# A change to a kernel

A Trainium2 kernel in Tile. Each change is traced through the code before it is run; then its result is given, and at the end why.

## The inputs

The reference program's inputs, by name, type and shape:

~~~text
x: float32 [4, 32, 32, 384]
L0_conv_w_q: float32 [384, 384]
L0_conv_b_q: float32 [384]
L0_conv_w_off0: float32 [3, 3, 64, 384]
L0_conv_b_off0: float32 [384]
L0_conv_ln_g: float32 [384]
L0_conv_ln_b: float32 [384]
L0_conv_w_offp: float32 [64, 2]
L0_conv_w_k: float32 [384, 384]
L0_conv_b_k: float32 [384]
L0_conv_w_v: float32 [384, 384]
L0_conv_b_v: float32 [384]
L0_conv_w_out: float32 [384, 384]
L0_conv_b_out: float32 [384]
L0_conv_rpe: float32 [63, 63, 6]
L1_conv_Wqkv: float32 [384, 1152]
L1_conv_Wg: float32 [384, 384]
L1_conv_bg: float32 [384]
L1_conv_Wconv: float32 [3, 3, 1, 384]
L1_conv_bconv: float32 [384]
L1_conv_Wproj: float32 [384, 384]
L1_conv_sim_alpha: float32 [1]
L1_conv_sim_beta: float32 [1]
L1_conv_group_gamma: float32 [1]
L3_conv_Wv: float32 [384, 384]
L3_conv_bv: float32 [384]
L3_conv_Wa: float32 [384, 81]
L3_conv_ba: float32 [81]
~~~

## The kernel

This version passes the check below. Parts that the changes do not touch are left out, as marked.

~~~python
from contextlib import ExitStack, contextmanager
import numpy as np
import concourse.bass as bass
import concourse.tile as tile
from concourse import mybir
from concourse.masks import make_identity
F32 = mybir.dt.float32
I32 = mybir.dt.int32
AF = mybir.ActivationFunctionType
ALU = mybir.AluOpType
AX = mybir.AxisListType
PSUM = bass.MemoryType.PSUM
DRAM = bass.MemoryType.DRAM
P = 128
NB, HW, C = 4, 32, 384
N = HW * HW
KC = C // P
NJ = N // P
G, GC = 6, 64
NH1, HD1 = 12, 32
M1 = N // 4
PW = HW + 2
NWIN = HW
WIN = HW // 2 + 2
TAB = NWIN + WIN - 1
UP = 2 * TAB - 1
WROW = HW + 4
NSTRIP = HW // 2
STRIP = UP * WROW
SLOTS = N + HW + 2
ROWP = 385
C_BQ, C_BOFF, C_BK, C_BOUT, C_BG, C_BCONV, C_WCONV = range(7)
NCOL = 6 + 9
R_LNG, R_LNB, R_BV0, R_BV3 = 0, C, 2 * C, 3 * C
R_BA = 4 * C
R_WOFFP = R_BA + 81
R_SCAL = R_WOFFP + 2 * GC
NROW = R_SCAL + 3
DURING = (0, 4, 3)
EARLY = (12, 0, 14, 8, 8)
TRUNK_STEPS, FRONT_STEPS, LEAD = 1109.0, (714.0, 714.0, 714.0), 0.1
def bc(ap, axis, n):
    u = ap.unsqueeze(axis)
    shape = list(u.shape)
    shape[axis] = n
    return u.broadcast_to(shape)
class Net:
    def __init__(self, ctx, tc, a):
        self.tc, self.nc, self.a = tc, tc.nc, a
        nc = self.nc
        pool = lambda name, bufs, **kw: ctx.enter_context(
            tc.tile_pool(name=name, bufs=bufs, **kw)
# ... lines 53 to 63 left out
    def nm(self, base):
        self.n += 1
        return f"{base}_{self.n}"
    def ct(self, shape, name, dt=F32):
        return self.const.tile(shape, dt, tag=name, name=name)
    def big(self):
        return self.ps2.tile([P, N], F32, tag="big", name=self.nm("big"))
    def bank(self):
        return self.ps1.tile([P, 512], F32, tag="bank", name=self.nm("bank"))
    def consts(self):
        nc, a = self.nc, self.a
        self.ident = self.ct([P, P], "ident")
        make_identity(nc, self.ident)
        self.ones = self.ct([P, P], "ones")
        nc.gpsimd.memset(self.ones, 1.0)
        self.eps = self.ct([P, 2], "eps")
        for i, v in enumerate((1e-5, 1e-3)):
            nc.gpsimd.memset(self.eps[:, i : i + 1], v)
        self.cols = self.ct([P, KC, NCOL], "cols")
        nc.sync.dma_start(self.cols, a["cols"].rearrange("(k p) v -> p k v", p=P))
    def more_consts(self):
        nc, a = self.nc, self.a
        self.rows = self.ct([P, NROW], "rows")
        nc.sync.dma_start(self.rows, a["rows"].partition_broadcast(P))
        self.boff = self.ct([P, KC, 2], "boff")
        src = a["cols"].rearrange("(k g c) v -> g c k v", g=2, c=GC)
# ... lines 90 to 121 left out
    def col(self, i, k):
        return self.cols[:, k, i : i + 1]
    def windows(self):
        nc, a = self.nc, self.a
        v = nc.vector
        self.steps = half = self.dram.tile([G, UP, UP], F32, tag="half", name="half")
        self.strips = self.dram.tile([G * NSTRIP * STRIP, 1], F32, tag="strips", name="strips")
        with self.tc.tile_pool(name="tabs", bufs=1) as tp:
            t0 = tp.tile([TAB, G, TAB], F32, tag="t0", name="t0")
            t1 = tp.tile([TAB, G, TAB], F32, tag="t1", name="t1")
# ... lines 132 to 136 left out
            for i, (t, m) in enumerate(((t0, TAB), (t1, n))):
                u = tp.tile([TAB, G, UP], F32, tag=f"u{i}", name=f"u{i}")
# ... lines 139 to 154 left out
    def cut(self):
        dst = self.strips.rearrange("(g s r c) o -> g s r (c o)", g=G, s=NSTRIP, c=WROW)
        for g in range(G):
            row = self.steps[g]
            src = bass.AP(row.tensor, row.offset, [[4, NSTRIP], [UP, UP], [1, WROW]])
            self.nc.sync.dma_start(dst[g], src)
    def scratch(self):
        self.pairs = []
        for i in range(2):
            t = self.dram.tile([G * SLOTS, 2 * GC], F32, tag=f"pairs{i}", name=f"pairs{i}")
            self.pairs.append(t)
        dram = lambda name, shape: self.dram.tile(shape, F32, tag=name, name=name)
        self.x0 = [dram(f"x0_{i}", [C, N]) for i in range(2)]
        self.x1 = [dram(f"x1_{i}", [C, N]) for i in range(2)]
        self.qd, self.kd, self.xgd, self.yd = (dram(n, [C, N]) for n in ("qd", "kd", "xgd", "yd"))
# ... lines 170 to 175 left out
        self.den = [dram(f"den{h}", [1, N]) for h in range(G)]
        self.rden = [dram(f"rden{h}", [1, N]) for h in range(G)]
        self.lse = [dram(f"lse{p}", [2, N]) for p in range(NH1 // 2)]
        self.skew = [
            self.dram.tile([NJ, P * ROWP], F32, tag=f"skew{i}", name=f"skew{i}")
            for i in range(2)
        ]
    def borders(self):
        nc = self.nc
        zero = self.ct([P, GC], "zero")
        nc.gpsimd.memset(zero, 0.0)
        top, tail = HW + 1, SLOTS - N - 1
        for t in self.pairs:
            v = t.rearrange("(g s) (y c) -> s g y c", g=G, y=2)
            for first, last, y in (
                (0, top, 0), (top + N, SLOTS, 0), (0, 1, 1), (1 + N, SLOTS, 1)
            ):
                nc.sync.dma_start(v[first:last, :, y, :], bc(zero[0 : last - first], 1, G))
    def weights(self, name, lo=0):
        t = self.wts.tile([P, KC, C], F32, tag="w", name=self.nm("w"))
        src = self.a[name][:, lo : lo + C].rearrange("(k p) d -> p k d", p=P)
        self.nc.sync.dma_start(t, src)
        return t
    def conv_weights(self, k):
        t = self.wts.tile([P, KC, C], F32, tag="w", name=self.nm("w"))
        flat = t.rearrange("p k d -> p (k d)")
        self.nc.sync.dma_start(flat, self.a["w_off"][k * P : (k + 1) * P, :])
        return flat.rearrange("p (t c) -> p t c", t=9)
    def fetch(self, b):
        pass
    def fetch_w(self, name):
        pass
    def load(self):
        pass
    def layer0(self, b):
        if b == 0:
            for _ in self.front.layer0(b):
                pass
            self.done = self.ahead = 0.0
            self.fronts = (
                w / FRONT_STEPS[i - 1] for i in range(1, NB) for w in self.front.layer0(i)
            )
    def layer1(self, b):
        pass
    def layer2(self):
        pass
    def layer3(self, b, out):
        for w in self.trunk.image(b, out):
            self.done += w / TRUNK_STEPS
            while self.ahead < self.done + LEAD:
                self.ahead += next(self.fronts, 1.0)
        assert self.ahead >= min(b + 1, NB - 1)
class Lane:
    def __init__(self, net, side):
        self.net, self.side = net, side
    def __getattr__(self, name):
        return getattr(self.net, name)
    def wt(self, shape, tag, bufs=1, dt=F32):
        return self.work.tile(shape, dt, tag=tag, name=self.nm(tag), bufs=bufs)
    @contextmanager
    def scope(self, name):
        outer = self.__dict__.get("work")
        with self.tc.tile_pool(name=self.nm(name), bufs=1, side=self.side) as self.work:
            yield
        self.work = outer
    def stats(self, mv, x, k):
        v = self.nc.vector
        st = self.stat.tile([P, 2, 6], F32, tag="gn_st", name=self.nm("gn_st"), bufs=2)
        for h in range(2):
            v.bn_stats(st[:, h, :], x[:, k, h * 512 : (h + 1) * 512])
        v.bn_aggr(mv[:, k, :], st.rearrange("p h s -> p (h s)"))
    def moments(self):
        self.stat = self.work
        return self.wt([P, KC, 2], "gn_mv", 2)
    def norm(self, x, out, mv=None, gmat=None):
        for _ in self.norm_steps(x, out, mv, gmat):
            pass
    def norm_steps(self, x, out, mv=None, gmat=None):
# ... lines 254 to 267 left out
        ps = self.bank()[:, 0 : 2 * KC]
# ... lines 269 to 277 left out
        sums = ps.rearrange("p (k o) -> p k o", o=2)
# ... lines 279 to 286 left out
        nc.scalar.activation(rstd, rstd, AF.Sqrt, bias=self.eps[:, 0:1])
        yield from (None,) * 4
        nc.vector.reciprocal(rstd, rstd)
        for k in range(KC):
# ... lines 291 to 301 left out
            )
    def dense_t(self, w, src, ko, lo=0, kis=range(KC), ps=None):
        nc = self.nc
        if ps is None:
# ... lines 306 to 319 left out
        return ps
    def dense_n(self, src, w, j, lo=0, n=C):
        nc = self.nc
        ps = self.bank()
        for ki in range(KC):
            nc.tensor.matmul(
                ps[:, 0:n],
                src[:, ki, j * P : (j + 1) * P],
                w[:, ki, lo : lo + n],
                start=ki == 0,
                stop=ki == KC - 1,
            )
        return ps[:, 0:n]
class Front(Lane):
    def layer0(self, b):
        nc, v = self.nc, self.nc.vector
        with self.scope("l0"):
# ... lines 337 to 346 left out
            if b == 0:
                with ExitStack() as stack:
                    room = lambda name: stack.enter_context(
                        self.tc.tile_pool(name=self.nm(name), bufs=1, side="left")
# ... lines 351 to 394 left out
    def positions(self, oall, js, tmp, w4, sidx):
        nc, v = self.nc, self.nc.vector
        NC = len(js) * G
# ... lines 398 to 416 left out
        qi, gt = s("ix_qi", I32), s("ix_gt")
        def floor(out, q, top):
            v.tensor_copy(qi, q)
            v.tensor_copy(out, qi)
            v.tensor_tensor(gt, out, q, ALU.is_gt)
            v.tensor_tensor(out, out, gt, ALU.subtract)
            v.tensor_scalar(out, out, float(top), 0.0, ALU.min, ALU.max)
# ... lines 424 to 429 left out
        def index(out, hi, lo, mul, which):
            v.scalar_tensor_tensor(fi2, hi, float(mul), lo, ALU.mult, ALU.add)
            v.tensor_tensor(fi, fi, bc(self.gofs[:, which, :], 1, len(js)), ALU.add)
            return v.tensor_copy(out, fi2).ins
# ... lines 434 to 436 left out
        one = self.wt([P, 2, NC], "ix_one")
# ... lines 438 to 465 left out
        src = self.a["x"][b].rearrange("(j p) c -> p j c", p=P)
# ... lines 467 to 499 left out
        for _ in self.norm_steps(x, xh, None, gmat):
# ... lines 501 to 528 left out
    def project(self, xh, ko, w):
        ps = self.dense_t(w, xh, ko)
        self.nc.scalar.activation(
            self.qpad[:, ko, 1 : 1 + HW, 1 : 1 + HW],
            ps.rearrange("p (y x) -> p y x", y=HW),
            AF.Identity,
            bias=self.col(C_BQ, ko),
        )
    def convolve(self, oT, k, woff):
        nc, qpad = self.nc, self.qpad
        ps = self.big().rearrange("p (g n) -> p g n", g=2)
# ... lines 540 to 609 left out
        for _ in range(EARLY[0]):
# ... lines 611 to 618 left out
        def gather(j):
            gat = self.wt([P, G, 2, 2 * GC], "gat", 3)
            for g in range(G):
                pin(nc.gpsimd.indirect_dma_start(
                    out=gat[:, g].rearrange("p l c -> p (l c)"),
                    out_offset=None,
                    in_=pairs[:, :],
                    in_offset=bass.IndirectOffsetOnAxis(
                        ap=sidx[:, j * G + g : j * G + g + 1], axis=0
                    ),
                ))
            return gat
# ... lines 631 to 682 left out
        def turn(j, xs):
            ps = self.bank()
            for k in range(KC):
                t = nc.tensor.transpose(
                    ps[:, k * P : (k + 1) * P], xs[:, k * P : (k + 1) * P], self.ident
                )
                if k == 0:
                    pin(t)
            nc.scalar.copy(
                xsT[:, :, j * P : (j + 1) * P],
                ps[:, 0:C].rearrange("p (k n) -> p k n", k=KC),
            )
# ... lines 695 to 699 left out
        def value(j):
            v.tensor_tensor(
                va[:, j, :].rearrange("p (g c) -> p g c", g=G)[:, :, 0:GC],
                self.dense_n(xsT, w, j).rearrange("p (g c) -> p g c", g=G),
                bv.rearrange("p (g c) -> p g c", g=G),
                ALU.add,
            )
# ... lines 707 to 764 left out
    def load_keys(self, h):
        src = self.k0[h * GC : (h + 1) * GC, :].rearrange("c (i u n) -> u c i n", u=2, n=P)
        for u in range(2):
            self.nc.sync.dma_start(
                self.kz[h % 2][u * GC : (u + 1) * GC, :].rearrange("c (i n) -> c i n", n=P),
                src[u],
            )
        other = slice((1 - h % 2) * GC, (2 - h % 2) * GC)
        self.nc.sync.dma_start(self.qs[other, :], self.q0[h * GC : (h + 1) * GC, :])
    def values_of(self, h, j):
        at = h * (GC + 1) - h % 2 * GC
        return self.va[:, j, at : at + P]
    def logits_of(self, h, q, j):
        u, HH = j % 2, HW // 2
        rows = slice(u * GC, (u + 1) * GC)
        if u == h % 2:
            mov = self.qpad[rows, h // 2, 1 + HH * q : 1 + HH * (q + 1), 1 : 1 + HW]
        else:
            mov = self.qs[rows, q * HH * HW : (q + 1) * HH * HW]
        return self.kz[h % 2][rows, j // 2 * P : (j // 2 + 1) * P], mov
    def head0(self, h, q):
# ... lines 786 to 788 left out
        rows = slice(r0, r0 + GC)
        HH, HN = HW // 2, N // 2
# ... lines 791 to 828 left out
        NI = HN // P
        ps = self.bank()
# ... lines 831 to 834 left out
        top = self.wt([P, NI], "top", 2)
# ... lines 836 to 838 left out
        ps = self.bank()
# ... lines 840 to 854 left out
        den = self.sums_of(h, po, logits[0])
        nc.sync.dma_start(self.den[h][:, q * HN : (q + 1) * HN], den)
        yield 3
    def sums_of(self, h, po, to):
        near = slice(32, 64) if h % 2 else slice(64, 65)
        self.nc.scalar.copy(to[near, :], po[near, :])
        o0 = GC - h % 2
        return to[o0 : o0 + 1, :]
    def heads0(self, room):
        nc, v, pin = self.nc, self.nc.vector, self.tc.keep_in_program_order
        f = self.f
        HH, HN = HW // 2, N // 2
        NI = HN // P
        blocks = [(h, q, j) for h in range(G) for q in range(2) for j in range(NJ)]
        n = len(blocks)
        AHEAD, SUB, OUT = 5, 10, 12
        win, z, dg, lg, ps, half, dens, inv = {}, {}, {}, {}, {}, {}, {}, {}
        first, work = room("l0f"), None
        def tile_of(shape, tag, bufs):
            pool = first if tag in ("win", "z", "dg") else work
            return pool.tile(shape, F32, tag=tag, name=self.nm(tag), bufs=bufs)
        def queries(h, q):
            return self.qpad[:, h // 2, 1 + HH * q : 1 + HH * (q + 1), 1 : 1 + HW]
        def rows(h):
            return slice(GC * (h % 2), GC * (h % 2) + GC)
# ... lines 880 to 915 left out
                top = tile_of([P, NI], "top", 2)
# ... lines 917 to 931 left out
        def turn(t):
# ... lines 933 to 999 left out
            if t > 0 and t % NJ == 0 and t <= n:
                top = tile_of([P, NI], "top", 2)
# ... lines 1002 to 1005 left out
                pin(nc.gpsimd.tensor_tensor(
                    diag, bc(self.ident, 1, NI), bc(top, 2, P), ALU.mult
                ))
            if 0 <= t < n:
                m, j = divmod(t, NJ)
                if t % 2 == 0:
                    pin(v.tensor_tensor(lg[t], ps[t], lg[t], ALU.add))
                if j == 0:
                    half[m] = tile_of([P, HN], "rmax", 1)
                else:
                    first = lg[t - 1] if j == 1 else half[m]
                    pin(v.tensor_tensor(half[m], first, ps[t] if t % 2 else lg[t], ALU.max))
                if j == NJ - 1:
                    half[m, "t"] = self.bank()
                    for i in range(NI):
                        cols = slice(i * P, (i + 1) * P)
                        pin(nc.tensor.transpose(half[m, "t"][:, cols], half[m][:, cols], self.ident))
            if t > 1 and t % NJ == 1 and t <= n + 1:
                m = (t - 2) // NJ
                half[m, "b"] = tile_of([P, HN], "tb", 2)
# ... lines 1026 to 1031 left out
            if 0 <= o < n:
# ... lines 1033 to 1038 left out
                ))
            if t > 0 and t % NJ == 0 and t <= n:
                m = (t - 1) // NJ
                half[m, "p"] = self.bank()
                pin(nc.tensor.matmul(
                    half[m, "p"], self.ones, diag.rearrange("p i n -> p (i n)"),
                    start=True, stop=True,
                ))
            o = t - OUT - 1
            if 0 <= o < n and o % NJ == NJ - 1:
                h, q, j = blocks[o]
                po, own = half[o // NJ, "o"], rows(h)
                pin(nc.scalar.copy(
                    queries(h, q)[own], po[own, :].rearrange("p (y x) -> p y x", y=HH)
                ))
                near, o0 = (slice(32, 64), GC - 1) if h % 2 else (slice(GC, GC + 1), GC)
                pin(nc.scalar.copy(half[o // NJ, "b"][near, :], po[near, :]))
                den = half[o // NJ, "b"][o0 : o0 + 1, :]
                if h < G - 2:
                    nc.sync.dma_start(self.den[h][:, q * HN : (q + 1) * HN], den)
            for step in range(4):
                o = t - OUT - 2 - step
                if 4 * (G - 2) // 2 * NJ <= o < n and o % NJ == NJ - 1:
                    quotient(step, o // NJ, *blocks[o][0:2])
            o = t - OUT - 2
            for step, late in enumerate((0, 4, 9)):
                if late <= o < late + n - 4 * NJ and (o - late) % (4 * NJ) == 4 * NJ - 1:
                    divide(step, (o - late) // (4 * NJ))
        yield 0
# ... lines 1068 to 1087 left out
    def over_sums(self, k):
        nc, v = self.nc, self.nc.vector
        t = self.wt([P, 2, NJ], "dens", 2)
        for r in range(2):
            h = 2 * k + r
            nc.sync.dma_start(t[:, r, :], self.den[h].rearrange("o (p i) -> (o p) i", p=P))
        v.reciprocal(t, t)
        for r in range(2):
            h = 2 * k + r
            nc.sync.dma_start(self.rden[h].rearrange("o (p i) -> (o p) i", p=P), t[:, r, :])
        HH, HN = HW // 2, N // 2
# ... lines 1099 to 1108 left out
class Early(Front):
    def conv_weights(self, k):
        return Net.conv_weights(self, k)
    def begin(self, b):
        nc = self.nc
        with self.scope("l0p"), self.tc.tile_pool(
# ... lines 1115 to 1127 left out
class Trunk(Lane):
    def whole(self):
        work, self.work = self.work, self.keep
        t = self.wt([P, 4 * N], "whole")
        self.work = work
        return t, t[:, 0 : KC * N].rearrange("p (k n) -> p k n", k=KC)
    def start(self, b):
        x = self.whole()[1]
        for k in range(KC):
            self.nc.sync.dma_start(x[:, k, :], self.x1[b % 2][k * P : (k + 1) * P, :])
        self.begun = x, self.weights("gmat")
    def image(self, b, out):
        x, gmat = self.begun
        self.norm(x, x, None, gmat)
        self.xh = x
        yield 15
        with self.scope("l1y"):
            self.q4, self.k4 = self.wt([P, N], "q4"), self.wt([P, N], "k4")
            self.xg = self.wt([P, N], "xg")
            yield from self.layer1(b)
            yield from self.layers23(b, out)
    def layer1(self, b):
        with self.scope("l1"):
            self.pair_tiles()
            with self.scope("l1a"):
                yield from self.inputs1(b)
            with self.scope("l1b"):
                self.load_sums(1)
                self.sim = self.whole()[0].rearrange("p (h r m n) -> p h r m n", h=2, r=2, m=2)
                self.sims(0)
                self.sims(1)
                for p in range(NH1 // 2):
                    yield from self.pair(p)
    def inputs1(self, b):
# ... lines 1162 to 1165 left out
        for k in range(KC):
# ... lines 1167 to 1170 left out
            nc.scalar.activation(
                xp[:, 1:, 1:],
                ps.rearrange("p (y x) -> p y x", y=HW),
                AF.Identity,
                bias=self.col(C_BG, k),
            )
            acc = raw[:, k, :].rearrange("p (y x) -> p y x", y=HW // 2)
            for t in range(9):
                dy, dx = divmod(t, 3)
                tap = xp[:, dy : dy + HW - 1 : 2, dx : dx + HW - 1 : 2]
                wc = self.col(C_WCONV + t, k)
# ... lines 1182 to 1188 left out
        def product(w, ko, dst):
            t = self.wt([P, N], "qk", 2)
            for h in range(2):
                ps, out = self.bank(), t[:, h * 512 : (h + 1) * 512]
                for ki in range(KC):
                    nc.tensor.matmul(
                        ps,
                        w[:, ki, ko * P : (ko + 1) * P],
                        xh[:, ki, h * 512 : (h + 1) * 512],
                        start=ki == 0,
                        stop=ki == KC - 1,
                    )
                if dst is self.qd:
                    nc.scalar.mul(out, ps, HD1**-0.5)
                else:
                    v.tensor_copy(out, ps)
            nc.sync.dma_start(dst[ko * P : (ko + 1) * P, :], t)
        def values(js):
            for j in js:
                ps = self.dense_n(xh, wv, j)
                t = self.wt([P, C], "vn", 3)
                nc.scalar.copy(t, ps)
                nc.sync.dma_start(self.vd[j * P : (j + 1) * P, :], t)
        product(wq, 0, self.qd)
        product(wk, 0, self.kd)
        self.load_sums(0)
        self.load_pair(0)
        st = self.sums_state()
        yield 14
        inv = self.wt([KC * 32, N + M1], "inv")
        psx, psc = self.big(), self.bank()
        for k in range(KC):
            out = slice(32 * k, 32 * k + 32)
            sq = self.wt([P, N + M1], "sq", 3)
            nc.scalar.activation(
                sq[:, 0:N].rearrange("p (y x) -> p y x", y=HW), pads[k][:, 1:, 1:], AF.Square
            )
            nc.scalar.activation(sq[:, N:], raw[:, k, :], AF.Square)
            for ps, src in ((psx[:, 0:512], 0), (psx[:, 512:N], 512), (psc[:, 0:M1], N)):
                nc.tensor.matmul(
                    ps[out, :],
                    self.hsum,
                    sq[:, src : src + ps.shape[-1]],
                    start=True,
                    stop=True,
                )
        nc.scalar.activation(inv[:, 0:N], psx[0 : KC * 32, :], AF.Sqrt)
        nc.scalar.activation(inv[:, N:], psc[0 : KC * 32, 0:M1], AF.Sqrt)
        product(wq, 1, self.qd)
        yield 14
        by_row = lambda a: a.rearrange("h (q i) -> (h q) i", q=8)
        heads = [(slice(4 * k, 4 * k + 4), slice(32 * k, 32 * k + 4)) for k in range(KC)]
        for to, rows in heads:
            nc.sync.dma_start(self.nd[to, :], inv[rows, :])
        norms = self.wt([NH1 * 8, (N + M1) // 8], "norms")
        nc.sync.dma_start(norms, by_row(self.nd))
        v.tensor_scalar(norms, norms, 1e-12, None, ALU.max)
        ready = v.reciprocal(norms, norms)
        self.net.ready = ready.ins
        nc.sync.dma_start(by_row(self.rnd), norms)
        for to, rows in heads:
            nc.sync.dma_start(inv[rows, :], self.rnd[to, :])
        self.sums_step(0, st)
        product(wk, 1, self.kd)
        yield 14
        self.sums_step(1, st)
        product(wq, 2, self.qd)
        wv = self.weights("Wqkv", 2 * C)
        yield 14
        self.sums_step(2, st)
        product(wk, 2, self.kd)
        self.sums_step(3, st)
        yield 14
        for k in range(KC):
            if k > 0:
                self.sums_step(3 + k, st)
            rows = slice(k * P, (k + 1) * P)
            t = self.wt([P, N + M1], "sq", 3)
            parts = [(N, M1, raw[:, k, :], t[:, N:])]
            for h in range(2):
                out = t[:, h * 512 : (h + 1) * 512].rearrange("p (y x) -> p y x", x=HW)
                parts.append((h * 512, 512, pads[k][:, 1 + 16 * h : 17 + 16 * h, 1:], out))
            for at, n, src, out in parts:
                ps = self.bank()[:, 0:n]
                nc.tensor.matmul(
                    ps, self.hall[:, k, :], inv[:, at : at + n], start=True, stop=True
                )
                if at < N:
                    ps = ps.rearrange("p (y x) -> p y x", x=HW)
                v.tensor_tensor(out, src, ps, ALU.mult)
            nc.sync.dma_start(self.xgd[rows, :], t[:, 0:N])
            nc.sync.dma_start(self.gcd[rows, :], t[:, N:])
            if k == 0:
                self.load_groups(0)
            values(range(k, k + 1))
            yield 8
        for i in range(2):
            self.sums_step(6 + i, st)
            values(range(3 + i, 4 + i))
        self.sums_row(0, self.sums_log(st))
        self.load_lse(0)
        values(range(5, NJ))
        yield 28
    def pair_tiles(self):
        nc = self.nc
        self.qks = [[self.wt([P, N], f"{t}{i}") for t in ("qa", "ka")] for i in range(2)]
        self.gc = self.wt([P, P], "gc")
        for r in range(2):
            rest = slice(64 * r + HD1, 64 * r + 64)
            for qa, ka in self.qks:
                nc.gpsimd.memset(qa[rest, :], 0.0)
                nc.gpsimd.memset(ka[rest, :], 1.0)
    def load_sums(self, p):
        ch = slice(p * 64, (p + 1) * 64)
        for h in range(2):
            rows = slice(64 * h, 64 * (h + 1))
            self.nc.sync.dma_start(self.q4[rows, :], self.qd[ch, :])
            self.nc.sync.dma_start(self.k4[rows, 0:512], self.kd[ch, h * 512 : (h + 1) * 512])
    def load_pair(self, p):
        for r in range(2):
            c0, r0 = (2 * p + r) * HD1, 64 * r
            for t, src in zip(self.qks[p % 2], (self.qd, self.kd)):
                self.nc.sync.dma_start(t[r0 : r0 + HD1, :], src[c0 : c0 + HD1, :])
    def load_lse(self, p):
        for r in range(2):
            row = 64 * r + HD1
            self.nc.sync.dma_start(
                self.qks[p % 2][0][row : row + 1, :], self.lse[p][r : r + 1, :]
            )
    def load_groups(self, p):
        nc = self.nc
        ch = slice(p * 64, (p + 1) * 64)
        for m in range(2):
            rows = slice(64 * m, 64 * (m + 1))
            nc.sync.dma_start(self.xg[rows, :], self.xgd[ch, :])
            nc.sync.dma_start(self.gc[rows, :], self.gcd[ch, m * P : (m + 1) * P])
    def sums_state(self):
        return [self.wt([P, 2, NJ], t) for t in ("nmax", "den")]
    def sums_step(self, i, st):
        nc, v = self.nc, self.nc.vector
        nmax, den = st
        ps = [self.big() for _ in range(2)]
        for h in range(2):
            for r in range(2):
                c = 2 * h + r
                rows = slice(HD1 * c, HD1 * (c + 1))
                nc.tensor.matmul(
                    ps[r][:, h * 512 : (h + 1) * 512],
                    self.q4[rows, i * P : (i + 1) * P],
                    self.k4[rows, 0:512],
                    start=True,
                    stop=True,
                )
        for r in range(2):
            with self.tc.high_priority():
                top = v.tensor_reduce(
                    nmax[:, r, i : i + 1], ps[r], AX.X, ALU.max, negate=True
                )
                self.net.topped = top.ins
                nc.scalar.activation(
                    ps[r],
                    ps[r],
                    AF.Exp,
                    bias=nmax[:, r, i : i + 1],
                    accum_out=den[:, r, i : i + 1],
                )
    def sums_log(self, st):
        nc, v = self.nc, self.nc.vector
        nmax, den = st
        d = self.wt([P, 2, NJ], "dsum")
        e = self.wt([P, 2, NJ], "dexp")
        ln2 = float(np.log(2.0))
        with self.tc.high_priority():
            v.tensor_copy(d, den.bitcast(I32))
            v.tensor_scalar(d, d, ln2 / 2**23, -(127.0 - 0.043) * ln2, ALU.mult, ALU.add)
            for _ in range(2):
                nc.scalar.activation(e, d, AF.Exp, scale=-1.0)
                v.tensor_tensor(e, e, den, ALU.mult)
                v.scalar_tensor_tensor(d, e, -1.0, d, ALU.add, ALU.add)
            v.tensor_tensor(d, nmax, d, ALU.subtract)
        return d
    def sums_row(self, p, d):
        nc = self.nc
        ps = self.bank()
        nc.tensor.transpose(ps[0 : 2 * NJ, 0:P], d.rearrange("p r i -> p (r i)"), self.ident)
        row = self.wt([2 * NJ, P], "lrow")
        nc.scalar.copy(row, ps[0 : 2 * NJ, 0:P])
        nc.sync.dma_start(self.lse[p].rearrange("r (i n) -> (r i) n", i=NJ), row)
    def sims(self, h):
        nc = self.nc
        ps = [self.big().rearrange("p (r n) -> p r n", r=2) for _ in range(2)]
        for m in range(2):
            for r in range(2):
                rows = slice(64 * m + 32 * r, 64 * m + 32 * r + 32)
                nc.tensor.matmul(
                    ps[m][:, r, :],
                    self.gc[rows, :],
                    self.xg[rows, h * 512 : (h + 1) * 512],
                    start=True,
                    stop=True,
                )
        for m in range(2):
            out = self.sim[:, h, :, m, :]
            nc.scalar.activation(
                out, ps[m], AF.Tanh, bias=self.half[:, 1:2], scale=self.half[:, 0:1]
            )
            nc.vector.tensor_scalar(out, out, 1.0, None, ALU.add)
    def pair(self, p):
        nc, v = self.nc, self.nc.vector
        st = self.sums_state() if p + 1 < NH1 // 2 else None
        qa, ka = self.qks[p % 2]
        sim = self.sim
        if p == 5:
            for k, t in enumerate((self.q4, self.k4, self.xg[0:64, :])):
                nc.sync.dma_start(t, self.yd[k * P : k * P + t.shape[0], :])
        vn = self.wt([P, NJ, 2 * HD1], "vp", 2)
        nc.sync.dma_start(
            vn, self.vd[:, p * 64 : (p + 1) * 64].rearrange("(j q) c -> q j c", q=P)
        )
        if p + 1 < NH1 // 2:
            self.load_pair(p + 1)
            self.load_groups(p + 1)
        av = self.bank()
        kept = {}
        yield 6
        late = []
        def values(j, es, tot):
            rt = self.wt([P, 2], "rt", 2)
            v.scalar_tensor_tensor(rt, tot[:, :, 0], 1e-8, tot[:, :, 1], ALU.add, ALU.add)
            v.reciprocal(rt, rt)
            vs = self.wt([P, 2, HD1], "vs", 2)
            v.tensor_tensor(
                vs, vn[:, j].rearrange("p (r c) -> p r c", r=2), bc(rt, 2, HD1), ALU.mult
            )
            for h in range(2):
                for r in range(2):
                    r0 = HD1 * (2 * h + r)
                    nc.tensor.matmul(
                        av[r0 : r0 + HD1, :],
                        vs[:, r, :],
                        es[h][:, r, :],
                        start=j == 0,
                        stop=j == NJ - 1,
                    )
        for j in range(NJ):
# ... lines 1434 to 1446 left out
            for h in range(2):
                cols = slice(h * 512, (h + 1) * 512)
                ps = self.big().rearrange("p (r n) -> p r n", r=2)
                for r in range(2):
                    rows = slice(64 * r, 64 * r + 64)
                    nc.tensor.matmul(
                        ps[:, r, :],
                        ka[rows, j * P : (j + 1) * P],
                        qa[rows, cols],
                        start=True,
                        stop=True,
                    )
                e = self.wt([P, 2, 512], "e", 4)
                nc.scalar.activation(e, ps, AF.Exp)
                es.append(e)
            keeps = {}
            def product(h, r):
                e = es[h]
                i0, i1 = 4 * h, 4 * h + 4
                mid = min(max(j, i0), i1)
                first = max(j + 1, i0)
                if first < i1 and h not in keeps:
                    n = i1 - first
                    tag = f"gn{n}" if h == j // 4 else f"gf{j}"
                    keeps[h] = self.wt([P, 2, n * P], tag)
                    for i in range(first, i1):
                        kept[j, i] = keeps[h][:, :, (i - first) * P : (i - first + 1) * P]
                ps = self.bank()
                for i in range(i0, mid):
                    last = nc.tensor.transpose(
                        ps[:, (i - i0) * P : (i - i0 + 1) * P], kept[i, j][:, r, :], self.ident
                    )
                if mid < i1:
                    for m in range(2):
                        last = nc.tensor.matmul(
                            ps[:, (mid - i0) * P :],
                            sg[:, r, m, :],
                            sim[:, h, r, m, (mid - i0) * P :],
                            start=m == 0,
                            stop=m == 1,
                        )
                v.scalar_tensor_tensor(
                    e[:, r, :], ps, self.gam[:, 1:2], e[:, r, :], ALU.add, ALU.mult,
                    accum_out=tot[:, r, h : h + 1],
                )
                if first < i1:
                    nc.scalar.copy(keeps[h][:, r, :], ps[:, (first - i0) * P :])
                return last.ins
            parts = [(0, 0), (0, 1), (1, 0), (1, 1)]
            split = 2 if j < NJ // 2 else 3
            for h, r in parts[:split]:
                last = product(h, r)
            with self.tc.issue_after(last):
                if st and j < 2:
                    self.sums_step(2 * j, st)
                elif st and j < 6:
                    self.sums_step(j + 2, st)
                elif st and j == 6:
                    self.sums_row(p + 1, logs)
                    self.load_lse(p + 1)
                    self.sims(0)
            yield 7
            for h, r in parts[split:]:
                last = product(h, r)
            with self.tc.issue_after(last):
                if st and j < 2:
                    self.sums_step(2 * j + 1, st)
                elif st and j == 7:
                    self.sims(1)
            if late:
                values(*late.pop())
            late.append((j, es, tot))
            if st and j == 5:
                logs = self.sums_log(st)
                if p + 2 < NH1 // 2:
                    self.load_sums(p + 2)
            yield 7
        values(*late.pop())
        y = self.wt([P, 512], "y")
        nc.scalar.copy(y, av)
        out = self.yd[p * 64 : (p + 1) * 64, :] if p < 5 else self.xg[64:P, :]
        for h in range(2):
            nc.sync.dma_start(out[:, h * 512 : (h + 1) * 512], y[64 * h : 64 * h + 64, :])
    def layers23(self, b, out):
        with self.scope("l23"):
            whole, self.x = self.whole()
            self.spare = whole[:, KC * N :].rearrange("p (y x) -> p y x", y=HW)
            yield from self.out1(b)
            yield from self.layer2()
            yield from self.layer3(b, out)
    def out1(self, b):
        nc, v = self.nc, self.nc.vector
        for k in range(KC):
            nc.scalar.dma_start(self.x[:, k, :], self.x1[b % 2][k * P : (k + 1) * P, :])
        w = self.weights("Wproj")
        y = (self.q4, self.k4, self.xg)
        self.mv = [self.moments() for _ in range(2)]
        ps = {}
        def part(ko, ks):
            if ko not in ps:
                ps[ko] = self.big()
            for h in range(2):
                for ki in ks:
                    nc.tensor.matmul(
                        ps[ko][:, h * 512 : (h + 1) * 512],
                        w[:, ki, ko * P : (ko + 1) * P],
                        y[ki][:, h * 512 : (h + 1) * 512],
                        start=ki == 0,
                        stop=ki == KC - 1,
                    )
# ... lines 1557 to 1563 left out
    def layer2(self):
        nc, v = self.nc, self.nc.vector
        with self.scope("l2"):
            xp = self.wt([P, KC, HW, HW + 4], "xp")
            for lo in (0, HW + 2):
# ... lines 1569 to 1571 left out
            band = self.weights("band")
            num, den = [], []
            def squares(k):
                sq = self.wt([P, HW, HW + 4], "sq", 3)
                nc.scalar.activation(sq, xp[:, k], AF.Square)
                two = self.wt([P, HW, HW + 2], "t", 2)
                v.tensor_tensor(two, xp[:, k, :, 0 : HW + 2], xp[:, k, :, 1 : HW + 3], ALU.add)
                ps = self.big()
                for h in range(2):
                    rows = slice(16 * h, 16 * h + 16)
                    for i, src in enumerate(
                        (two[:, rows, 0:HW], two[:, rows, 2 : 2 + HW], xp[:, k, rows, 4 : 4 + HW])
                    ):
                        nc.tensor.matmul(
                            ps[:, h * 512 : (h + 1) * 512],
                            self.ident,
                            src,
                            start=i == 0,
                            stop=i == 2,
# ... lines 1591 to 1599 left out
                for lo in (0, HW - 2):
                    e = d[:, :, lo : lo + 2]
                    v.tensor_tensor(e, e, bc(self.wnorm[:, lo : lo + 2], 1, HW), ALU.mult)
                den.append(d.rearrange("p y x -> p (y x)"))
            def box20(src, ko):
                ps = self.big()
                near = [k for k in range(KC) if abs(k - ko) <= 1]
                for q in range(2):
                    for k in near:
                        nc.tensor.matmul(
                            ps[:, q * 512 : (q + 1) * 512],
                            band[:, k, ko * P : (ko + 1) * P],
                            src[k][:, q * 512 : (q + 1) * 512],
                            start=k == near[0],
                            stop=k == near[-1],
# ... lines 1615 to 1617 left out
            def denominator(ko):
                ps = box20(den, ko)
                none = self.wt([P, HW * (HW + 4)], "sq", 3)[:, 0:N]
                nc.scalar.activation(none, ps, AF.Sign)
                nc.scalar.activation(
                    none, none, AF.Identity, bias=self.ones[:, 0:1], scale=-1.0
                )
                dn = self.wt([P, N], "dn", 2)
# ... lines 1626 to 1629 left out
                nc.scalar.activation(r, dn, AF.Ln)
                nc.scalar.activation(r, r, AF.Exp, scale=-1.0)
                v.tensor_tensor(dn, dn, r, ALU.mult)
                v.scalar_tensor_tensor(r, dn, 2.0, r, ALU.subtract, ALU.mult)
# ... lines 1634 to 1649 left out
    def layer3(self, b, out):
        nc, v = self.nc, self.nc.vector
        skew = self.skew[b % 2]
        with self.scope("l3"):
            xh = self.wt([P, KC, N], "xh")
            urow = self.wt([P, NJ, ROWP], "urow")
# ... lines 1656 to 1663 left out
            for h in range(2):
# ... lines 1665 to 1673 left out
                nc.scalar.activation(
                    lt[:, h * 512 : (h + 1) * 512], ps, AF.Identity, bias=self.ba[:, 0:1]
                )
            yield 15
            av = attn.rearrange("p j (a q) -> p (j a) q", q=9)
            red = self.wt([P, NJ * 9], "red")
            for h in range(2):
                ps = self.bank()[:, 0 : NJ // 2 * 81]
                half = slice(NJ // 2 * 9 * h, NJ // 2 * 9 * (h + 1))
                for j in range(NJ // 2):
                    at = h * 512 + j * P
                    nc.tensor.transpose(
                        ps[:, j * 81 : (j + 1) * 81],
                        lt[:, at : at + P],
                        self.ident[0:81, 0:81],
                    )
                pv = ps.rearrange("p (a q) -> p a q", q=9)
                v.tensor_reduce(red[:, half], pv, AX.X, ALU.max)
                v.tensor_tensor(av[:, half, :], pv, bc(red[:, half], 2, 9), ALU.subtract)
            af = attn.rearrange("p j a -> p (j a)")
            nc.scalar.activation(af, af, AF.Exp)
            v.tensor_reduce(red, av, AX.X, ALU.add)
            v.reciprocal(red, red)
            v.tensor_tensor(av, av, bc(red, 2, 9), ALU.mult)
            vals = self.wt([P, NJ, C], "vals")
            def values(js):
                for j in js:
                    ps = self.dense_n(xh, w, j)
                    v.tensor_tensor(
                        vals[:, j, :], ps, self.rows[:, R_BV3 : R_BV3 + C], ALU.add
                    )
            values(range(NJ // 2))
            ps = self.big()
            for j in range(NJ):
                nc.tensor.transpose(
# ... lines 1709 to 1764 left out
            for i in range(NJ):
                pt = self.big()
                for k in range(KC):
                    nc.tensor.transpose(
# ... lines 1769 to 1840 left out
def kernel(**inputs):
# ... lines 1842 to 1845 left out
    a = {
        k: nc.dram_tensor(f"in_{k}", v.shape, F32, kind="ExternalInput").ap()
        for k, v in arrays.items()
    }
    out = nc.dram_tensor("out_0", (NB, N, C), F32, kind="ExternalOutput").ap()
    with tile.TileContext(nc) as tc, ExitStack() as ctx:
        net = Net(ctx, tc, a)
# ... lines 1853 to 1865 left out
~~~

## The check

Each version is built for the chip and then run in the instruction-level simulator with its race detector on. The run must end, and the outputs must be finite and agree with the reference within bounds. A version can fail by a data race, a semaphore race, a deadlock, NaN or inf, wrong values, a read of memory that it has not written, or a refusal by the build. The simulator fills memory that was never written with NaN and refuses most reads of bytes that still belong to an earlier tile. Tile gives a tile its slot at its first write; tiles of one tag take their slots in the order in which the code first writes them, while other ready work may be reordered; a deadlock over slots is found when the kernel is built.

## Change 1, to the kernel above

~~~diff
--- before.py
+++ after.py
@@ -1248,20 +1248,25 @@
         nc.sync.dma_start(by_row(self.rnd), norms)
         for to, rows in heads:
             nc.sync.dma_start(inv[rows, :], self.rnd[to, :])
-        self.sums_step(0, st)
+        self.sums_step(2 * (0), st)
+        self.sums_step(2 * (0) + 1, st)
         product(wk, 1, self.kd)
         yield 14
-        self.sums_step(1, st)
+        self.sums_step(2 * (1), st)
+        self.sums_step(2 * (1) + 1, st)
         product(wq, 2, self.qd)
         wv = self.weights("Wqkv", 2 * C)
         yield 14
-        self.sums_step(2, st)
+        self.sums_step(2 * (2), st)
+        self.sums_step(2 * (2) + 1, st)
         product(wk, 2, self.kd)
-        self.sums_step(3, st)
+        self.sums_step(2 * (3), st)
+        self.sums_step(2 * (3) + 1, st)
         yield 14
         for k in range(KC):
             if k > 0:
-                self.sums_step(3 + k, st)
+                self.sums_step(2 * (3 + k), st)
+                self.sums_step(2 * (3 + k) + 1, st)
             rows = slice(k * P, (k + 1) * P)
             t = self.wt([P, N + M1], "sq", 3)
             parts = [(N, M1, raw[:, k, :], t[:, N:])]
@@ -1283,7 +1288,8 @@
             values(range(k, k + 1))
             yield 8
         for i in range(2):
-            self.sums_step(6 + i, st)
+            self.sums_step(2 * (6 + i), st)
+            self.sums_step(2 * (6 + i) + 1, st)
             values(range(3 + i, 4 + i))
         self.sums_row(0, self.sums_log(st))
         self.load_lse(0)
@@ -1299,11 +1305,20 @@
                 nc.gpsimd.memset(qa[rest, :], 0.0)
                 nc.gpsimd.memset(ka[rest, :], 1.0)
     def load_sums(self, p):
-        ch = slice(p * 64, (p + 1) * 64)
-        for h in range(2):
-            rows = slice(64 * h, 64 * (h + 1))
-            self.nc.sync.dma_start(self.q4[rows, :], self.qd[ch, :])
-            self.nc.sync.dma_start(self.k4[rows, 0:512], self.kd[ch, h * 512 : (h + 1) * 512])
+        self.p4 = p
+        by_4 = lambda c0, src: bc(src[c0 : c0 + HD1, :], 0, 4)
+        for r in range(2):
+            c0 = (2 * p + r) * HD1
+            for c in range(4):
+                rows = slice(HD1 * c, HD1 * (c + 1))
+                self.nc.sync.dma_start(
+                    self.k4[rows, 256 * r : 256 * (r + 1)],
+                    self.kd[c0 : c0 + HD1, 256 * c : 256 * (c + 1)],
+                )
+                if r == 0:
+                    self.nc.sync.dma_start(self.q4[rows, :], self.qd[c0 : c0 + HD1, :])
+                else:
+                    self.nc.sync.dma_start(self.k4[rows, 512:N], self.qd[c0 : c0 + HD1, 0:512])
     def load_pair(self, p):
         for r in range(2):
             c0, r0 = (2 * p + r) * HD1, 64 * r
@@ -1327,30 +1342,29 @@
     def sums_step(self, i, st):
         nc, v = self.nc, self.nc.vector
         nmax, den = st
-        ps = [self.big() for _ in range(2)]
-        for h in range(2):
-            for r in range(2):
-                c = 2 * h + r
-                rows = slice(HD1 * c, HD1 * (c + 1))
-                nc.tensor.matmul(
-                    ps[r][:, h * 512 : (h + 1) * 512],
-                    self.q4[rows, i * P : (i + 1) * P],
-                    self.k4[rows, 0:512],
-                    start=True,
-                    stop=True,
-                )
-        for r in range(2):
-            with self.tc.high_priority():
-                top = v.tensor_reduce(
-                    nmax[:, r, i : i + 1], ps[r], AX.X, ALU.max, negate=True
-                )
-                self.net.topped = top.ins
-                nc.scalar.activation(
-                    ps[r],
-                    ps[r],
-                    AF.Exp,
-                    bias=nmax[:, r, i : i + 1],
-                    accum_out=den[:, r, i : i + 1],
+        r, i = divmod(i, NJ)
+        ps = self.big()
+        for c in range(4):
+            rows = slice(HD1 * c, HD1 * (c + 1))
+            at = self.k4[rows, 512 + i * P :] if r and i < 4 else self.q4[rows, r * (i - 4) * P + (1 - r) * i * P :]
+            nc.tensor.matmul(
+                ps[:, c * 256 : (c + 1) * 256],
+                at[:, 0:P],
+                self.k4[rows, 256 * r : 256 * (r + 1)],
+                start=True,
+                stop=True,
+            )
+        with self.tc.high_priority():
+            top = v.tensor_reduce(nmax[:, r, i : i + 1], ps, AX.X, ALU.max, negate=True)
+            self.net.topped = top.ins
+            nc.scalar.activation(
+                ps, ps, AF.Exp, bias=nmax[:, r, i : i + 1], accum_out=den[:, r, i : i + 1]
+            )
+        if r == 0 and i == 3:
+            c0 = (2 * self.p4 + 1) * HD1
+            for c in range(4):
+                nc.sync.dma_start(
+                    self.q4[HD1 * c : HD1 * (c + 1), 0:512], self.qd[c0 : c0 + HD1, 512:N]
                 )
     def sums_log(self, st):
         nc, v = self.nc, self.nc.vector
@@ -1498,9 +1512,10 @@
                 last = product(h, r)
             with self.tc.issue_after(last):
                 if st and j < 2:
-                    self.sums_step(2 * j, st)
+                    self.sums_step(4 * j, st)
+                    self.sums_step(4 * j + 1, st)
                 elif st and j < 6:
-                    self.sums_step(j + 2, st)
+                    self.sums_step(2 * j + 4, st)
                 elif st and j == 6:
                     self.sums_row(p + 1, logs)
                     self.load_lse(p + 1)
@@ -1510,7 +1525,10 @@
                 last = product(h, r)
             with self.tc.issue_after(last):
                 if st and j < 2:
-                    self.sums_step(2 * j + 1, st)
+                    self.sums_step(4 * j + 2, st)
+                    self.sums_step(4 * j + 3, st)
+                elif st and j < 6:
+                    self.sums_step(2 * j + 5, st)
                 elif st and j == 7:
                     self.sims(1)
             if late:
~~~

### Trace

1. The hunks in order.
- `inputs1`, first hunk: each `sums_step(n, st)` becomes steps 2n and 2n+1, covering indices 0 to 11. Touches `nmax`, `den`, tag `big`.
- `inputs1`, second hunk: the closing loop issues indices 12 to 15 before `sums_log(st)`.
- `load_sums`: sets `self.p4 = p`, defines the unused `by_4`, and fills `k4[:, 0:512]`, `k4[:, 512:N]` and `q4` in four groups of 32 partitions.
- `sums_step`: splits the index by `divmod(i, NJ)`, takes one `big()` tile instead of two, issues four matmuls of 256 columns, one reduce, one Exp, and reloads `q4[:, 0:512]` when `r == 0 and i == 3`.
- `pair`, first slot: indices 4j and 4j+1 for j < 2, and 2j+4 for j from 2 to 5.
- `pair`, second slot: indices 4j+2 and 4j+3 for j < 2, and 2j+5 for j from 2 to 5.

2. Do the indices cover all sixteen entries? NJ = 1024/128 = 8. In `inputs1` the printed calls give 0,1; 2,3; 4,5; 6,7; then k = 1 gives 8,9 and k = 2 gives 10,11; the last loop gives 12,13 and 14,15. In `pair`, j = 0 gives 0 to 3, j = 1 gives 4 to 7, j = 2 gives 8,9, j = 3 gives 10,11, j = 4 gives 12,13, j = 5 gives 14,15. `logs = self.sums_log(st)` at `j == 5` follows index 15 in the code. Indices 0 to 7 are r = 0 and 8 to 15 are r = 1, so each `nmax[:, r, i]` and `den[:, r, i]` has one writer before `sums_log` reads it.

3. What does `load_sums` write? For head 2p+r, `c0 = (2 * p + r) * HD1`. Partitions 32c to 32c+31 of `k4`, columns 256r to 256r+255, receive keys 256c to 256c+255, shape [32, 256] on both sides. For r = 0, `q4[rows, :]` receives all 1024 queries of the even head in each group. For r = 1, `k4[rows, 512:N]` receives queries 0 to 511 of the odd head, shape [32, 512]. For p = 5, r = 1, c0 = 352 and the rows end at 384 = C. The column ranges 0:256, 256:512 and 512:1024 of `k4` are disjoint and fill the tile, so no read there meets unwritten bytes.

4. The stationary operand `at`, by hand.
- r = 0, i = 0: `q4[rows, 0:]`; i = 7: `q4[rows, 896:]`, of which `[:, 0:P]` ends at 1024.
- r = 1, i = 0: `k4[rows, 512:]`; i = 3: `k4[rows, 896:]`, which is queries 384 to 511 of the odd head.
- r = 1, i = 4: offset 1·0·128 + 0 = 0 in `q4`; i = 7: offset 384, ending at 512.

The last case needs queries 512 to 1023 of the odd head in `q4[:, 0:512]`, which the reload writes from `qd[c0 : c0 + HD1, 512:N]`. All slices stay inside their tiles and pick the intended queries.

5. Does the reload destroy data still needed? It is traced after the matmuls of index 3. Indices 0 to 3 read `q4` columns 0 to 511, indices 4 to 7 read columns 512 to 1023, and indices 12 to 15 read the reloaded columns. Tile tracks these accesses on the tile `q4`, so the DMA waits for the earlier readers and the later matmuls wait for the DMA. Its source `qd` is a DRAM pool tile, and rows 32 to 63 for p4 = 0 come from `product(wq, 0, self.qd)`.

6. Is `self.p4` the right pair? `load_sums(0)` precedes index 3 in `inputs1`. `layer1` calls `load_sums(1)` after `inputs1` ends and before `pair(0)`, whose steps serve pair 1. Inside `pair(p)`, `load_sums(p + 2)` comes at j = 5, after index 15, while index 3 falls at j = 0. For p = 4, `p + 2 < 6` is false, and `pair(5)` has `st = None`. At every reload `p4` names the pair being summed.

7. PSUM banks of the new matmuls. `big()` is [128, 1024] fp32, 4096 bytes per partition, which is two banks of 2048 bytes. The outputs are:
- c = 0: operands on partitions 0 to 31, bytes 0 to 1023, first bank.
- c = 1: partitions 32 to 63, bytes 1024 to 2047, first bank.
- c = 2: partitions 64 to 95, bytes 2048 to 3071, second bank.
- c = 3: partitions 96 to 127, bytes 3072 to 4095, second bank.

Each output lies inside one bank and spans all 128 partitions, since `at[:, 0:P]` has 128 columns. Each matmul has `start=True, stop=True`, so a later start clears written-bits but leaves the neighbour's data, and nothing accumulates afterwards.

8. Are two writers of one bank in different row tiles? The Trainium skill, "TensorE: Matmul & The Clock Gate", states that operands sliced at partitions 32i to 32i+32 land in distinct row groups and that such matmuls run concurrently, starting a few nanoseconds apart. So c = 0 and c = 1 are row tiles 0 and 32, adjacent on the TensorE queue, both writing the first bank in all four quadrants. The Trainium skill, "PSUM — Partial Sum Buffer", states that different row tiles cannot use one bank at the same time, that software must synchronise them, and that such a pair raises the collision error at four or more fp32 columns. These matmuls write 256 columns each.

9. Does any line separate them? The removed code sent c = 2h + r to `ps[r][:, h * 512 : (h + 1) * 512]`, so four row tiles had four banks across two tiles. The new code has two banks for four row tiles. The loop holds no other instruction and no manual dependency. The column ranges 0:256 and 256:512 are disjoint, so no data dependency links the two. Tile gives two TensorE instructions on one bank queue order only, and start and finish in program order still lets the two overlap in time. The conflict stands for c = 0 with c = 1, and again for c = 2 with c = 3, in every call.

10. Remaining places. The reduce on VectorE reads `ps` after all four writes, and the Exp on ScalarE waits on `nmax[:, r, i : i + 1]`, so those two engines are ordered. Each call holds one `big` tile where the old call held two, and its release depends only on its own reduce and Exp, which adds no slot cycle. The depth of `ps2` is set in `__init__`, which is left out. No SBUF tile is added. The lines of `pair` from 1434 to 1446 are left out as well.

11. Weighing. Indices, shapes, the reload and `p4` all close, so the arithmetic matches the old version. One fault remains, and it is structural on every schedule: two row tiles write one PSUM bank with nothing between them. It is first met at `self.sums_step(2 * (0), st)` in `inputs1` of image 0, between the matmuls into `ps[:, 0:256]` and `ps[:, 256:512]`. The forecast is a PSUM bank conflict reported as a data race.

Verdict before the run: it fails with a data race (chance of passing: 17 in 100).

### Result

The version failed with a data race.

~~~text
PsumBankConflict: PSUM bank conflict (core 0): PE WRITE(big_769_3746) and the earlier PE WRITE(big_769_3746) both use PSUM bank 2, partitions 0-31, and nothing orders them: the earlier instruction is PE instruction #918 and engine PE is only synchronized with PE instructions through #910. PSUM collision: two Tensor Engine matmuls from different row tiles (stationary operands at SBUF partitions 0 and 32, tiling mode 32x128) write the same PSUM bank quadrant (partitions 0-127 and 0-127) without ordering. The PE array runs different row tiles of one tiling mode concurrently; on trn2 this is NRT error 1004 (PSUM_COLLISION) at 4 or more fp32 columns per matmul and silently wrong sums at 1-2 columns.
Prior Instruction I-3747 :  PE Matmult wait:S[DMAHW2_49]>=320 out=[dt.float32@big_769_3746_set:[[1024, 128], [1, 256]]] in=[dt.float32@k4_701_3409_set:[[1024, 32], [1, 256]], dt.float32@q4_700_3408_set:[[1024, 32], [1, 128]]] start_tensor_calc=True stop_tensor_calc=True tile_size=(32, 128) tile_position=(0, 0) 
Current Instruction I-3748 :  PE Matmult wait:S[DMAHW0_49]>=320 out=[dt.float32@big_769_3746_set+256:[[1024, 128], [1, 256]]] in=[dt.float32@k4_701_3409_set+32768:[[1024, 32], [1, 256]], dt.float32@q4_700_3408_set+32768:[[1024, 32], [1, 128]]] start_tensor_calc=True stop_tensor_calc=True tile_size=(32, 128) tile_position=(32, 0) 
~~~

## Trying a fix

Steps 8 and 9 found this fault. The message's instructions I-3747 and I-3748 are c = 0 and c = 1, writing big_769_3746 at columns 0 and 256 of PSUM bank 2 from row tiles 0 and 32. A repair must give each bank one row tile, with 512 keys per group.

~~~diff
--- before.py
+++ after.py
@@ -1306,18 +1306,9 @@
                 nc.gpsimd.memset(ka[rest, :], 1.0)
     def load_sums(self, p):
-        self.p4 = p
-        by_4 = lambda c0, src: bc(src[c0 : c0 + HD1, :], 0, 4)
-        for r in range(2):
-            c0 = (2 * p + r) * HD1
-            for c in range(4):
-                rows = slice(HD1 * c, HD1 * (c + 1))
-                self.nc.sync.dma_start(
-                    self.k4[rows, 256 * r : 256 * (r + 1)],
-                    self.kd[c0 : c0 + HD1, 256 * c : 256 * (c + 1)],
-                )
-                if r == 0:
-                    self.nc.sync.dma_start(self.q4[rows, :], self.qd[c0 : c0 + HD1, :])
-                else:
-                    self.nc.sync.dma_start(self.k4[rows, 512:N], self.qd[c0 : c0 + HD1, 0:512])
+        ch = slice(p * 64, (p + 1) * 64)
+        for h in range(2):
+            rows = slice(64 * h, 64 * (h + 1))
+            self.nc.sync.dma_start(self.q4[rows, :], self.qd[ch, :])
+            self.nc.sync.dma_start(self.k4[rows, 0:512], self.kd[ch, h * 512 : (h + 1) * 512])
     def load_pair(self, p):
         for r in range(2):
@@ -1343,13 +1334,13 @@
         nc, v = self.nc, self.nc.vector
         nmax, den = st
-        r, i = divmod(i, NJ)
+        i, r = divmod(i, 2)
         ps = self.big()
-        for c in range(4):
+        for h in range(2):
+            c = 2 * h + r
             rows = slice(HD1 * c, HD1 * (c + 1))
-            at = self.k4[rows, 512 + i * P :] if r and i < 4 else self.q4[rows, r * (i - 4) * P + (1 - r) * i * P :]
             nc.tensor.matmul(
-                ps[:, c * 256 : (c + 1) * 256],
-                at[:, 0:P],
-                self.k4[rows, 256 * r : 256 * (r + 1)],
+                ps[:, h * 512 : (h + 1) * 512],
+                self.q4[rows, i * P : (i + 1) * P],
+                self.k4[rows, 0:512],
                 start=True,
                 stop=True,
@@ -1361,10 +1352,4 @@
                 ps, ps, AF.Exp, bias=nmax[:, r, i : i + 1], accum_out=den[:, r, i : i + 1]
             )
-        if r == 0 and i == 3:
-            c0 = (2 * self.p4 + 1) * HD1
-            for c in range(4):
-                nc.sync.dma_start(
-                    self.q4[HD1 * c : HD1 * (c + 1), 0:512], self.qd[c0 : c0 + HD1, 512:N]
-                )
     def sums_log(self, st):
         nc, v = self.nc, self.nc.vector
~~~

Each step keeps its single big tile for one head, but each of its two banks now has one row tile. Indices 2n and 2n+1 give both heads of block n, on four different groups and separate tiles. All sixteen entries are still written before sums_log, and the reload of q4 is not needed. The remaining risk is the changed sequence of big tiles in pair, with the depth of ps2 and some lines left out. That risk looks modest. Chance of passing: 83 in 100.

The patched version passed the check.

The run confirms that the patched version passes, though it was not run on a chip. The patch cures the fault, keeping single-head steps with one `big` tile. It gives up the four 256-column row tiles inside a step, their `load_sums` layout, the `q4` reload and the head-by-head order. "a repair must give each bank one row tile" is too strong: a wait between the writes would also order them. No other printed place needs mending.

## Why change 1 failed

The rule that decides the case comes from the message and from the Trainium skill, "PSUM — Partial Sum Buffer": different row tiles may not write one bank × quadrant at the same time. Before the change, each of the four row tiles filled a 2048-byte bank of its own, through `ps[r][:, h * 512 : (h + 1) * 512]`, so queue order was enough.

A chip would be harmed: both sources give error 1004 at 4 or more fp32 columns, and these matmuls write 256.

The trace in hindsight. Steps 7, 8 and 9 decided the case and hold: the shared bank, the two row tiles, and nothing that orders them. The message confirms the pair and the 32x128 tiling.

Step 10 flagged the depth of `ps2` and part of `pair` as left out; the failing version was built, so Tile found no deadlock over slots, and the patched version passed too. The layout that steps 3 to 6 trace recounts correctly on paper, but no run tested its values: the first run stopped at the conflict and the patched version no longer uses it. The repeat at c = 2 and c = 3, which step 9 named, was not reached either, and it is absent from the patched version.

To carry over. When a change narrows or repacks the PSUM outputs of matmuls whose operands start at different 32-partition groups, convert each output range to a bank (512 fp32 columns) and check that no two row tiles of one tiling mode share a bank in the same quadrants without a wait or an explicit drain between them. Disjoint columns and TensorE program order do not separate them.
